# A change to a kernel

A Trainium2 kernel in Tile for eight cores. Each change is traced through the code before it is run; then its result is given, and at the end why.

## The inputs

From the reference program:

~~~python
kernel_name = 'mk_prb_d2_jaxref_r4_18b752'
~~~

The reference program's inputs, by name, type and shape, before any split over the cores:

~~~text
L0_attn_x: bfloat16 [8, 512, 256]
L0_attn_W_DKV: bfloat16 [256, 64]
L0_attn_W_UK: bfloat16 [64, 256]
L0_attn_W_UV: bfloat16 [64, 256]
L0_attn_W_UQ: bfloat16 [256, 256]
L0_attn_W_O: bfloat16 [256, 256]
L0_ffn_w1_w: bfloat16 [1024, 256]
L0_ffn_w1_s: bfloat16 [1024]
L0_ffn_w2_w: bfloat16 [1024, 256]
L0_ffn_w2_s: bfloat16 [1024]
L0_ffn_h1_w: bfloat16 [1024, 1024]
L0_ffn_h1_s: bfloat16 [1024]
L0_ffn_h2_w: bfloat16 [1024, 1024]
L0_ffn_h2_s: bfloat16 [1024]
L0_ffn_w3_w: bfloat16 [256, 1024]
L0_ffn_w3_s: bfloat16 [256]
L1_attn_Wqkv: bfloat16 [768, 256]
L1_attn_Wout: bfloat16 [256, 256]
L1_attn_Wpos: bfloat16 [16, 4]
L1_attn_coeffs: bfloat16 [4, 101]
L1_ffn_controller: bfloat16 [256, 16, 4]
L1_ffn_f1: bfloat16 [256, 16, 4, 64]
L1_ffn_f2: bfloat16 [16, 4, 64, 256]
L1_ffn_bias: bfloat16 [16, 4, 64]
~~~

## The kernel

This version passes the check below. Parts that the changes do not touch are left out, as marked.

~~~python
import numpy as np
import ml_dtypes
import concourse.bass as bass
import concourse.tile as tile
from concourse import mybir
from concourse.replica_groups import get_cc_xor_peer_info
BF = mybir.dt.bfloat16
F32 = mybir.dt.float32
I32 = mybir.dt.int32
A = mybir.ActivationFunctionType
OP = mybir.AluOpType
AX = mybir.AxisListType
_SHIFT = 20.0
_SUM_MIN = 1e-25
_SUM_MAX = 1e30
_BIAS_MAX = 4.0
_BATCH = ("core_a", "core_b", "hbm")
def input_shard_spec():
    return {"L0_attn_x": (_BATCH, None, None)}
def _const_bf16():
    c = np.zeros((128, 128 + 128 + 1024 + 32), np.float32)
    p = np.arange(128)
    c[:, 0:128] = np.eye(128)
    c[:, 128:256] = (np.arange(128)[None, :] >= p[:, None])
    u = np.abs(np.arange(1024) - 511).astype(np.float32)
    idx = np.round((u / np.float32(511)) * np.float32(127))
    idx = np.clip(idx, 0, 127)
    c[:, 256:288] = (p[:, None] // 16 == np.arange(32)[None, :])
    c[:, 288:1312] = np.maximum(idx[None, :] - p[:, None], 0) * (p[:, None] < 101)
    return c.astype(ml_dtypes.bfloat16)
def _const_f32():
    p = np.arange(128)
    c = np.zeros((128, 24), np.float32)
    c[:, 0] = (p // 16) % 2 == 0
    c[:, 1] = (p // 16) % 2 == 1
    c[:, 2:18] = np.linspace(0.0, 1e-6, 16, dtype=np.float32)[None, :]
    for m in range(4):
        c[:, 18 + m] = (p // 16) % 4 == m
    c[:, 22] = p % 2 == 0
    c[:, 23] = 4.0 * (p % 2 == 1)
    return c
def kernel(tc: tile.TileContext, ins: dict, outs: list) -> None:
# ... lines 43 to 46 left out
    b_scr = nc.dram_tensor("b_scr", [16, 1024], F32)
    e_scr = nc.dram_tensor("e_scr", [16, 1024], BF)
    i_scr = nc.dram_tensor("i_scr", [32, 64, 256], BF)
# ... lines 50 to 56 left out
    ):
        with tc.block(schedule_with_timeline_sim=True):
            def load2(name, d, cols, eng=nc.sync):
                t = wp.tile([128, 2, cols], BF, name=name)
                eng.dma_start(t[:], d.rearrange("(a p) c -> p a c", p=128))
                return t
            def loadT(name, d, rows_, cols):
                t = wp.tile([128, cols // 128, rows_], BF, name=name)
                nc.sync.dma_start_transpose(t[:], d)
                return t
            warm = rp.tile([128, 512], BF, name="warm", tag="P", bufs=6)
            nc.vector.memset(warm[:], 0.0)
            wps = pmm.tile([128, 512], F32, name="mm", tag="mm")
            for _ in range(19):
                nc.tensor.matmul(wps[:], warm[:, 0:128], warm[:], start=True, stop=True)
            x_sb = ap.tile([128, 4, 256], BF, name="x_sb")
            nc.sync.dma_start(x_sb[:], ins["L0_attn_x"][:, :, :].rearrange("o (t p) d -> p (o t) d", p=128))
            ca = wp.tile([128, 288], BF, name="ca")
            nc.scalar.dma_start(ca[:], cb_d[:, 0:288])
            ident, causal, blk = ca[:, 0:128], ca[:, 128:256], ca[:, 256:288]
            cf = wp.tile([128, 24], F32, name="cf")
# ... lines 78 to 81 left out
            wuk = wp.tile([64, 256], BF, name="wuk")
            nc.scalar.dma_start(wuk[:], ins["L0_attn_W_UK"][:, :])
            wuv = wp.tile([64, 256], BF, name="wuv")
# ... lines 85 to 87 left out
            rows = wp.tile([64, 128], BF, name="rows")
# ... lines 89 to 93 left out
            coef = wp.tile([4, 101], BF, name="coef")
            nc.gpsimd.dma_start(coef[:], ins["L1_attn_coeffs"][:, :])
            wposT = wp.tile([4, 16], BF, name="wposT")
            nc.gpsimd.dma_start(wposT[:], ins["L1_attn_Wpos"][:, :].rearrange("h f -> f h"), allow_slow_non_contiguous=True)
            w3s = wp.tile([128, 256], BF, name="w3s")
            nc.gpsimd.dma_start(w3s[:], ins["L0_ffn_w3_s"][:].partition_broadcast(128))
            h1T = loadT("h1T", ins["L0_ffn_h1_w"][:, :], 1024, 1024)
            cm = wp.tile([128, 1024], BF, name="cm")
# ... lines 102 to 108 left out
            def mmt(shape, dt=F32):
                return pmm.tile(shape, dt, name="mm", tag="mm")
            nh = ap.tile([128, 4], F32, name="nh")
            nc.gpsimd.memset(nh[:], -0.5)
            def transpose4(src, dst, flipped=None):
                for c in range(2):
                    ps = mmt([128, 512], BF)
                    for t in range(4):
                        nc.tensor.transpose(ps[:, 128 * t : 128 * t + 128], src[:, t, 128 * c : 128 * c + 128], ident)
                    nc.vector.tensor_copy(dst[:, c, :], ps[:])
                    if flipped is not None:
                        nc.vector.tensor_copy(
                            flipped[:, c, :].rearrange("p (t k) -> p t k", t=4),
                            ps[:].rearrange("p (t k) -> p t k", t=4)[:, :, ::-1],
                        )
            rec = ap.tile([128, 128], F32, name="rec")
            cnt = ap.tile([128, 2], BF, name="cnt")
            def count_safe(layer):
                r = rec[:, 64 * layer : 64 * layer + 64]
                ok = rp.tile([128, 64], F32, name="ok", tag="ok", bufs=2)
                nc.vector.tensor_scalar(ok[:], r, 1.0 / _SUM_MAX, None, OP.is_ge)
                nc.vector.scalar_tensor_tensor(
                    ok[:], r, 1.0 / _SUM_MIN, ok[:], OP.is_le, OP.mult, accum_out=cnt[:, layer : layer + 1]
                )
            def unsafe_flag():
                ps = mmt([1, 1])
                nc.tensor.matmul(ps[:], cnt[:, 0:1], ones[:], start=True, stop=False)
                nc.tensor.matmul(ps[:], b_ok[:], ones[0:16, :], start=False, stop=False)
                nc.tensor.matmul(ps[:], cnt[:, 1:2], ones[:], start=False, stop=True)
                flag = ap.tile([1, 1], I32, name="flag")
                nc.vector.tensor_scalar(flag[:], ps[:], 2 * 8192 + 16 - 0.5, None, OP.is_lt)
                return flag
            def safe_attention(qT, keys, v_sb, ctx, causal_layer):
                band = wp.tile([128, 896], F32, name="band", tag="w1T")
                if causal_layer:
                    nc.gpsimd.memset(band[:, 0:384], 0.0)
                    nc.gpsimd.memset(band[:, 384:896], -1e30)
                    nc.vector.tensor_tensor(band[:, 384:512], causal, ident, OP.subtract)
                    nc.vector.tensor_scalar(band[:, 384:512], band[:, 384:512], -1e30, None, OP.mult)
                with tc.For_i(0, 4, 1) as qt:
                    qx = rp.tile([128, 2, 128], BF, name="qx", tag="t2", bufs=2)
                    nc.vector.tensor_copy(qx[:], qT[:, :, bass.ds(qt * 128, 128)])
                    for h in range(16):
                        c = h // 8
                        rows_, kx = keys(h)
                        if not causal_layer:
                            band = wp.tile([128, 896], F32, name="band", tag="w1T")
                            nc.sync.dma_start(band[:], bass.AP(b_scr, 1024 * h, [[1, 128], [1, 896]]))
                        sps = psc.tile([128, 2, 512], F32, name="sps", tag="sps")
                        nc.tensor.matmul(sps[:, 0, :], qx[rows_, c, :], kx, start=True, stop=True)
                        lgt = rp.tile([128, 512], F32, name="lgt", tag="th", bufs=2)
                        if causal_layer:
                            nc.vector.scalar_tensor_tensor(
                                lgt[:], sps[:, 0, :], 0.25, band[:, bass.ds(384 - qt * 128, 512)], OP.mult, OP.add
                            )
                        else:
                            for kt in range(4):
                                k_ = slice(128 * kt, 128 * kt + 128)
                                nc.vector.scalar_tensor_tensor(
                                    lgt[:, k_], sps[:, 0, k_], 0.25, band[:, bass.ds(384 - 128 * kt + qt * 128, 128)], OP.mult, OP.add
                                )
                        st = rp.tile([128, 4], F32, name="sst", tag="sst")
                        nc.vector.tensor_reduce(st[:, 0:1], lgt[:], AX.X, OP.max)
                        nc.vector.tensor_scalar(st[:, 1:2], st[:, 0:1], -1.0, None, OP.mult)
                        P = rp.tile([128, 512], BF, name="P", tag="P", bufs=6)
                        nc.scalar.activation(P[:], lgt[:], A.Exp, bias=st[:, 1:2], accum_out=st[:, 2:3])
                        nc.vector.reciprocal(st[:, 3:4], st[:, 2:3])
                        tps = mmt([128, 512], BF)
                        for kt in range(4):
                            nc.tensor.transpose(tps[:, 128 * kt : 128 * kt + 128], P[:, 128 * kt : 128 * kt + 128], ident)
                        PT = rp.tile([128, 512], BF, name="PT", tag="P", bufs=6)
                        nc.vector.tensor_copy(PT[:], tps[:])
                        ops = mmt([128, 16])
                        for kt in range(4):
                            nc.tensor.matmul(
                                ops[:], PT[:, 128 * kt : 128 * kt + 128], v_sb[:, kt, h, 0:16], start=kt == 0, stop=kt == 3
                            )
                        nc.vector.tensor_scalar(
                            ctx[:, bass.ds(qt, 1), 16 * h : 16 * h + 16].rearrange("p a d -> p (a d)"), ops[:], st[:, 3:4], None, OP.mult
                        )
            eps = wp.tile([128, 1], F32, name="eps")
            nc.gpsimd.memset(eps[:], 1e-5)
            shift = wp.tile([128, 1], F32, name="shift")
            nc.gpsimd.memset(shift[:], -_SHIFT)
            ones = wp.tile([128, 1], BF, name="ones")
            nc.gpsimd.memset(ones[:], 1.0)
            blkf = ap.tile([128, 8], F32, name="blkf")
            nc.vector.tensor_copy(blkf[:], blk[:, 0:8])
            sc = wp.tile([128, 64], F32, name="sc")
# ... lines 198 to 200 left out
            w1h = wp.tile([128, 8], F32, name="w1h")
            nc.vector.tensor_scalar(w1h[:], sc[:, 0:8], 0.5, None, OP.mult)
            s12 = wp.tile([128, 8], F32, name="s12")
            nc.vector.tensor_tensor(s12[:], w1h[:], sc[:, 8:16], OP.mult)
            h1s, h2s, ebias = sc[:, 16:24], sc[:, 24:32], sc[:, 32:64]
            xn0 = ap.tile([128, 4, 256], BF, name="xn0")
            xn0T = ap.tile([128, 2, 512], BF, name="xn0T")
            st0 = ap.tile([128, 4, 6], F32, name="st0")
            mv0 = ap.tile([128, 4, 2], F32, name="mv0")
            rs0 = ap.tile([128, 4], F32, name="rs0")
# ... lines 211 to 225 left out
            qT = ap.tile([128, 2, 512], BF, name="qT", bufs=2)
            kE = ap.tile([128, 2, 512], BF, name="kE")
            kO = ap.tile([128, 2, 512], BF, name="kO")
            v_sb = ap.tile([128, 4, 16, 17], BF, name="v_sb", bufs=2)
            nc.gpsimd.memset(v_sb[:, :, :, 16:17], 1.0)
            ckvT = ap.tile([64, 512], BF, name="ckvT")
# ... lines 232 to 235 left out
            def qk0(c):
                ps = mmt([128, 512])
                for a in range(2):
                    nc.tensor.matmul(ps[:], wuq[:, a, 128 * c : 128 * c + 128], xn0T[:, a, :], start=a == 0, stop=a == 1)
                nc.scalar.copy(qT[:, c, :], ps[:])
                ps = mmt([128, 512])
                nc.tensor.matmul(ps[:], wuk[:, 128 * c : 128 * c + 128], ckvT[:], start=True, stop=True)
                nc.scalar.activation(kE[:, c, :], ps[:], A.Copy, scale=maskE)
                nc.vector.tensor_scalar(kO[:, c, :], ps[:], maskO, None, OP.mult)
# ... lines 245 to 251 left out
            ctx = ap.tile([128, 4, 256], BF, name="ctx", bufs=2)
            def score(dst, qT, kx, rows_, c, kt, q0, W):
                nc.tensor.matmul(
                    dst, kx[rows_, c, 128 * kt : 128 * kt + 128], qT[rows_, c, q0 : q0 + W], start=True, stop=True
                )
            def keys0(h):
                r = 32 * (h % 8 // 2)
                return slice(r, r + 32), (kO if h % 2 else kE)[r : r + 32, h // 8, :]
            def pv(cps, P, v_sb, kt, q0, heads, g, qts, first, last):
                for n, i in enumerate(heads):
                    for qt in qts:
                        nc.tensor.matmul(
                            cps[:, qt, i, :],
                            P(n)[:, 128 * qt - q0 : 128 * qt - q0 + 128],
                            v_sb[:, kt, 4 * g + i, :],
                            start=first and n == 0 and qt == qts[0],
                            stop=last and n == len(heads) - 1 and qt == qts[-1],
                            skip_group_check=True,
                        )
            def scores4(qT, kE, kO, g, kt, q0, W):
                sps = psc.tile([128, 2, 2, 256], F32, name="sps", tag="sps")
                for par, kx in enumerate((kE, kO)):
                    for j in range(2):
                        r = 64 * (g % 2) + 32 * j
                        score(sps[:, j, par, 0:W], qT, kx, slice(r, r + 32), g // 2, kt, q0, W)
                P = rp.tile([128, 2, 2, 256], BF, name="P", tag="P", bufs=6)
                e = nc.scalar.activation(P[:, :, :, 0:W], sps[:, :, :, 0:W], A.Exp, bias=shift[:], scale=0.25)
                return P, e
            def scores2(qT, kx, g, kt, q0, W):
                sps = psc.tile([128, 2, 512], F32, name="sps", tag="sps")
                for j in range(2):
                    r = 64 * (g % 2) + 32 * j
                    score(sps[:, j, 0:W], qT, kx, slice(r, r + 32), g // 2, kt, q0, W)
                P = rp.tile([128, 2, 512], BF, name="P", tag="P", bufs=6)
                e = nc.scalar.activation(P[:, :, 0:W], sps[:, :, 0:W], A.Exp, bias=shift[:], scale=0.25)
                return P, e
            def behind(ins, other):
                tc.add_manual_dep(
                    ins.ins,
                    other.ins.name,
                    mybir.DependencyInfo(mybir.DependencyClass.NoSync, mybir.DependencyReason.DATA),
                    reason="order on the engine",
                )
            def finish_group(cps, g, rec, ctx):
                rg = rec[:, 16 * g : 16 * g + 16].rearrange("p (t r) -> p t r", t=4)
                nc.vector.reciprocal(rg, cps[:, :, :, 16])
                nc.vector.tensor_tensor(
                    ctx[:, :, 64 * g : 64 * g + 64].rearrange("p t (r d) -> p t r d", r=4),
                    cps[:, :, :, 0:16],
                    rg.unsqueeze(3).to_broadcast([128, 4, 4, 16]),
                    OP.mult,
                )
            state = {}
            def l0_front(g, kt):
                W = 512 - 128 * kt
                q0 = 128 * kt
                out_ = []
                if W <= 256:
                    P, e = scores4(qT, kE, kO, g, kt, q0, W)
                    diag = P[:, :, :, 0:128].rearrange("p j k q -> p (j k) q")
                    nc.vector.tensor_tensor(diag, diag, causal.unsqueeze(1).to_broadcast([128, 4, 128]), OP.mult)
                    out_.append((lambda n: P[:, n // 2, n % 2, :], range(4)))
                else:
                    for par, kx in enumerate((kE, kO)):
                        P, e = scores2(qT, kx, g, kt, q0, W)
                        diag = P[:, :, 0:128]
                        nc.vector.tensor_tensor(diag, diag, causal.unsqueeze(1).to_broadcast([128, 2, 128]), OP.mult)
                        out_.append((lambda n, P=P: P[:, n, :], (par, 2 + par)))
                state["exp"] = e
                return out_
            def l0_back(g, kt, parts):
                if kt == 0:
                    state["cps"] = pctx.tile([128, 4, 4, 17], F32, name="cps", tag="cps")
                for n, (P, heads) in enumerate(parts):
                    pv(state["cps"], P, v_sb, kt, 128 * kt, heads, g, range(kt, 4), kt == 0 and n == 0, kt == 3)
                if kt == 3:
                    finish_group(state["cps"], g, rec[:, 0:64], ctx)
            hT = ap.tile([128, 8, 512], BF, name="hT")
            u1 = ap.tile([128, 8, 512], BF, name="u1")
            g1 = u1
            g2 = ap.tile([128, 8, 512], BF, name="g2", tag="hT")
            def ffn_in(m):
                if m % 2:
                    pair = psc.tile([128, 2, 512], F32, name="sps", tag="sps")
                    pa, pb = pair[:, 0, :], pair[:, 1, :]
                else:
                    pa, pb = mmt([128, 512])[:], mmt([128, 512])[:]
                for w, p_ in ((w1T, pa), (w2T, pb)):
                    for a in range(2):
                        nc.tensor.matmul(p_, w[:, a, 128 * m : 128 * m + 128], xn0T[:, a, :], start=a == 0, stop=a == 1)
                th = rp.tile([128, 512], F32, name="th", tag="th", bufs=2)
                nc.scalar.activation(th[:], pa, A.Tanh, scale=w1h[:, m : m + 1])
                t2 = rp.tile([128, 512], F32, name="t2", tag="t2", bufs=2)
                nc.vector.scalar_tensor_tensor(t2[:], th[:], 1.0, pa, OP.add, OP.mult)
                nc.vector.scalar_tensor_tensor(hT[:, m, :], pb, s12[:, m : m + 1], t2[:], OP.mult, OP.mult)
            def ffn_h1(m):
                ps = mmt([128, 512])
                for a in range(8):
                    nc.tensor.matmul(ps[:], h1T[:, a, 128 * m : 128 * m + 128], hT[:, a, :], start=a == 0, stop=a == 7)
                nc.vector.tensor_scalar(u1[:, m, :], ps[:], h1s[:, m : m + 1], None, OP.mult)
            b_ok = wp.tile([16, 1], BF, name="b_ok")
            E = wp.tile([128, 16, 896], BF, name="E")
            At = wp.tile([101, 16], BF, name="At")
            e_sb = ap.tile([16, 1024], BF, name="e_sb", tag="xn1F")
            def bias_rows(i):
                psb = mmt([16, 512])
                nc.tensor.matmul(psb[:], At[:], cm[0:101, 512 * i : 512 * i + 512], start=True, stop=True)
                return psb
            def position_bias():
                psA = mmt([101, 16])
                nc.tensor.matmul(psA[:], coef[:], wposT[:], start=True, stop=True)
                nc.vector.tensor_scalar(At[:], psA[:], 1.0 / 127.0, None, OP.mult)
                lim = wp.tile([16, 2], F32, name="lim")
                for i in range(2):
                    ps = bias_rows(i)
                    e_ = e_sb[:, 512 * i : 512 * i + 512]
                    nc.vector.tensor_reduce(lim[:, i : i + 1], ps[:], AX.X, OP.max, apply_absolute_value=True)
                    tb = rp.tile([16, 512], BF, name="tb", tag="tb", bufs=1)
                    nc.scalar.activation(e_, ps[:], A.Exp)
                    nc.vector.tensor_scalar(tb[:], ps[:], cf[0:16, 23:24], None, OP.mult)
                    nc.vector.scalar_tensor_tensor(e_, e_, cf[0:16, 22:23], tb[:], OP.mult, OP.add)
                nc.vector.tensor_scalar(lim[:, 1:2], lim[:, 1:2], _BIAS_MAX, None, OP.is_le)
                nc.vector.scalar_tensor_tensor(b_ok[:], lim[:, 0:1], _BIAS_MAX, lim[:, 1:2], OP.is_le, OP.mult)
                nc.sync.dma_start(e_scr[:, :], e_sb[:])
                nc.sync.dma_start(E[:], bass.AP(e_scr, 0, [[1, 128], [1024, 16], [1, 896]]))
            def store_bias():
                b_sb = ap.tile([16, 1024], F32, name="b_sb", tag="x1")
                for i in range(2):
                    nc.vector.tensor_copy(b_sb[:, 512 * i : 512 * i + 512], bias_rows(i)[:])
                nc.sync.dma_start(b_scr[:, :], b_sb[:])
            def load_f1():
                return load2("f1", ins["L1_ffn_f1"][:, :, :, :].rearrange("d e s f -> d (e s f)"), 4096)
            f1_fast = load_f1()
            f2 = wp.tile([128, 32, 256], BF, name="f2")
# ... lines 386 to 388 left out
            wqk = wp.tile([128, 2, 512], BF, name="wqk")
# ... lines 390 to 397 left out
            quads = [(g, kt) for g in range(4) for kt in range(4)]
            parts = {}
            for m in range(8):
                ffn_in(m)
                if m == 1:
                    parts[0] = l0_front(*quads[0])
                if m == 3:
                    qk0(1)
                if m == 5:
                    parts[1] = l0_front(*quads[1])
                    l0_back(*quads[0], parts[0])
            for i in range(2, 17):
                if i < 16:
                    parts[i] = l0_front(*quads[i])
                l0_back(*quads[i - 1], parts[i - 1])
                if i >= 4 and i % 2 == 0:
                    ffn_h1(i // 2 - 2)
                if i == 4:
# ... lines 416 to 421 left out
            def turn_ctx(ctx):
                ctxT = ap.tile([128, 2, 512], BF, name="ctxT")
                transpose4(ctx, ctxT)
                return ctxT
            def ffn_h2(hf, ms):
                cols = slice(256 * hf, 256 * hf + 256)
                for m in ms:
                    ps = mmt([128, 256])
                    for a in range(8):
                        nc.tensor.matmul(ps[:], h2T[:, a, 128 * m : 128 * m + 128], g1[:, a, cols], start=a == 0, stop=a == 7)
                    state["gelu"] = nc.scalar.activation(g2[:, m, cols], ps[:], A.Gelu, scale=h2s[:, m : m + 1])
            class Layer1:
                def __init__(self, ctxT, f1):
                    self.ctxT, self.f1 = ctxT, f1
                    self.x1 = ap.tile([128, 4, 256], F32, name="x1")
                    self.xn1 = ap.tile([128, 4, 256], BF, name="xn1")
                    self.xn1T = ap.tile([128, 2, 512], BF, name="xn1T", tag="xn0T")
                    self.xn1F = ap.tile([128, 2, 512], BF, name="xn1F", tag="xn1F")
                    self.st = ap.tile([128, 4, 6], F32, name="st1")
                    self.mv = ap.tile([128, 4, 2], F32, name="mv1")
                    self.rs = ap.tile([128, 4], F32, name="rs1")
                    self.qT = ap.tile([128, 2, 512], BF, name="qT", bufs=2)
                    self.kM = ap.tile([128, 4, 2, 512], BF, name="kM")
                    self.v = ap.tile([128, 4, 16, 17], BF, name="v_sb", bufs=2)
                    nc.gpsimd.memset(self.v[:, :, :, 16:17], 1.0)
                    self.ctx = ap.tile([128, 4, 256], BF, name="ctx", bufs=2)
                    self.lg = ap.tile([64, 32, 16], F32, name="lg")
                    self.mx = ap.tile([64, 32], F32, name="mx")
                    self.perm = ap.tile([64, 512], BF, name="perm")
                    self.permT = ap.tile([128, 4, 64], BF, name="permT")
                    self.R = wp.tile([128, 4, 8, 64], BF, name="R", tag="w1T")
                    self.S = wp.tile([128, 4, 4, 128], BF, name="S", tag="w2T")
                    self.selT = None
                def norm(self, hf):
                    x1, xn1, st, mv, rs = self.x1, self.xn1, self.st, self.mv, self.rs
                    pr = mmt([128, 2, 256])
                    for i in range(2):
                        t = 2 * hf + i
                        ts_ = slice(128 * t, 128 * t + 128)
                        ps = pr[:, i, :]
                        for c in range(2):
                            nc.tensor.matmul(
                                ps, self.ctxT[:, c, ts_], wo[:, c, :], start=c == 0 and i == 0, stop=False, skip_group_check=True
                            )
                        for a in range(8):
                            nc.tensor.matmul(
                                ps, g2[:, a, ts_], w3x[:, a, :], start=False, stop=a == 7 and i == 1, skip_group_check=True
                            )
                        nc.vector.tensor_tensor(x1[:, t, :], ps, x_sb[:, t, :], OP.add)
                        nc.vector.bn_stats(st[:, t, :], x1[:, t, :])
                        nc.vector.bn_aggr(mv[:, t, :], st[:, t, :])
                        nc.vector.tensor_scalar(rs[:, t : t + 1], mv[:, t, 1:2], 1e-5, None, OP.add)
                        nc.gpsimd.tensor_tensor(rs[:, t : t + 1], rs[:, t : t + 1], nh[:, 0:1], OP.pow)
                        nc.vector.tensor_scalar(
                            xn1[:, t, :], x1[:, t, :], mv[:, t, 0:1], rs[:, t : t + 1], OP.subtract, OP.mult
                        )
                def turn(self, hf):
                    for i in range(2):
                        t = 2 * hf + i
                        ts_ = slice(128 * t, 128 * t + 128)
                        tp = mmt([128, 2, 128], BF)
                        for c in range(2):
                            nc.tensor.transpose(tp[:, c, :], self.xn1[:, t, 128 * c : 128 * c + 128], ident)
                        nc.scalar.copy(self.xn1T[:, :, ts_], tp[:])
                        nc.vector.tensor_copy(self.xn1F[:, :, ts_], tp[:, :, ::-1])
                def keys(self, h):
                    r = 64 * (h % 4 // 2)
                    return slice(r, r + 64), self.kM[r : r + 64, 2 * (h % 8 // 4) + h % 2, h // 8, :]
                def qkv(self, hf):
                    cols = slice(256 * hf, 256 * hf + 256)
                    for c in range(2):
                        ps = mmt([128, 2, 256])
                        for which in (1, 0):
                            o = 256 * which + 128 * c
                            for a in range(2):
                                nc.tensor.matmul(
                                    ps[:, which, :],
                                    wqk[:, a, o : o + 128],
                                    self.xn1T[:, a, cols],
                                    start=a == 0,
                                    stop=a == 1,
                                )
                        kT = rp.tile([128, 256], BF, name="kT", tag="kT", bufs=2)
                        nc.vector.tensor_copy(
                            kT[:].rearrange("p (t k) -> p t k", t=2), ps[:, 1, :].rearrange("p (t k) -> p t k", t=2)[:, :, ::-1]
                        )
                        for m in range(4):
                            nc.vector.tensor_scalar(self.kM[:, m, c, cols], kT[:], cf[:, 18 + m : 19 + m], None, OP.mult)
                        nc.scalar.copy(self.qT[:, c, cols], ps[:, 0, :])
                    ps = mmt([128, 2, 256])
                    for i in range(2):
                        t = 2 * hf + i
                        for a in range(2):
                            nc.tensor.matmul(
                                ps[:, i, :], self.xn1F[:, a, 128 * t : 128 * t + 128], wqkvT[:, a, 512:768], start=a == 0, stop=a == 1
                            )
                    nc.vector.tensor_copy(
                        self.v[:, 2 * hf : 2 * hf + 2, :, 0:16], ps[:].rearrange("p t (h d) -> p t h d", h=16)
                    )
                def choose(self, hf):
                    gs = slice(16 * hf, 16 * hf + 16)
                    lg, mx, perm, permT, R, S = self.lg, self.mx, self.perm, self.permT, self.R, self.S
                    ps = mmt([64, 256])
                    for a in range(2):
                        nc.tensor.matmul(
                            ps[:], ctrl[:, a, :], self.xn1T[:, a, 256 * hf : 256 * hf + 256], start=a == 0, stop=a == 1
                        )
                    nc.vector.tensor_tensor(
                        lg[:, gs, :],
                        ps[:].rearrange("e (g t) -> e g t", t=16),
                        cf[0:64, 2:18].unsqueeze(1).to_broadcast([64, 16, 16]),
                        OP.add,
                    )
                    nc.vector.tensor_reduce(mx[:, gs], lg[:, gs, :], AX.X, OP.max)
                    nc.vector.tensor_tensor(
                        perm[:, 256 * hf : 256 * hf + 256].rearrange("e (g t) -> e g t", t=16),
                        lg[:, gs, :],
                        mx[:, gs].unsqueeze(2).to_broadcast([64, 16, 16]),
                        OP.is_equal,
                    )
                    t2_ = slice(2 * hf, 2 * hf + 2)
                    psP = mmt([128, 2, 64], BF)
                    for i in range(2):
                        t = 2 * hf + i
                        nc.tensor.transpose(psP[:, i, :], perm[:, 128 * t : 128 * t + 128], ident[0:64, 0:64])
                    nc.vector.tensor_copy(permT[:, t2_, :], psP[:])
                    for g in range(8):
                        op = nc.gpsimd.tensor_scalar(
                            R[:, t2_, g, :], permT[:, t2_, :], blkf[:, g : g + 1], 0.0, OP.mult, OP.add
                        )
                    return op
                def gather(self, hf):
                    if self.selT is None:
                        self.selT = ap.tile([128, 2, 64, 32], BF, name="selT", tag="u1")
                    for t in (2 * hf, 2 * hf + 1):
                        for c in range(2):
                            ps = mmt([128, 8, 64])
                            nc.tensor.matmul(
                                ps[:], self.xn1[:, t, 128 * c : 128 * c + 128], self.R[:, t, :, :], start=True, stop=True
                            )
                            nc.vector.tensor_copy(
                                self.selT[:, c, :, 8 * t : 8 * t + 8], ps[:].rearrange("p g e -> p e g")
                            )
                    for t in (2 * hf, 2 * hf + 1):
                        ps = mmt([128, 4, 128], BF)
                        for q in range(4):
                            nc.tensor.transpose(
                                ps[:, q, :], self.R[:, t, 2 * q : 2 * q + 2, :].rearrange("p g e -> p (g e)"), ident
                            )
                        nc.vector.tensor_copy(self.S[:, t, :, :], ps[:])
                def experts_in(self, b):
                    if b == 0:
                        self.innerT = ap.tile([128, 32, 32], BF, name="innerT")
                    if b >= 0:
                        ps = mmt([128, 16, 32])
                        for pr in range(16):
                            for half in range(2):
                                es = 2 * (16 * b + pr) + half
                                for a in range(2):
                                    nc.tensor.matmul(
                                        ps[64 * half : 64 * half + 64, pr, :],
                                        self.f1[:, a, 64 * es : 64 * es + 64],
                                        self.selT[:, a, es, :],
                                        start=a == 0,
                                        stop=a == 1,
                                    )
                        tmp = rp.tile([128, 16, 32], BF, name="itmp", tag="itmp", bufs=2)
                        nc.vector.tensor_tensor(
                            tmp[:], ps[:], ebias[:, 16 * b : 16 * b + 16].unsqueeze(2).to_broadcast([128, 16, 32]), OP.add
                        )
                        nc.vector.tensor_scalar(self.innerT[:, 16 * b : 16 * b + 16, :], tmp[:], 0.0, None, OP.max)
                def experts_out(self, cp):
                    if cp == 0:
                        self.inter = ap.tile([128, 8, 2, 256], BF, name="inter", tag="u1")
                    inter = self.inter
                    if cp >= 0:
                        pst = [mmt([128, 2, 256]) for _ in range(2)]
                        for c2 in range(2):
                            for j in range(4):
                                for half in range(2):
                                    pr = 4 * (2 * cp + c2) + j
                                    nc.tensor.matmul(
                                        pst[half][32 * j : 32 * j + 32, c2, :],
                                        self.innerT[64 * half : 64 * half + 64, pr, :],
                                        f2[64 * half : 64 * half + 64, pr, :],
                                        start=True,
                                        stop=True,
                                        skip_group_check=True,
                                    )
                        for half in range(2):
                            nc.vector.tensor_copy(inter[:, 2 * cp : 2 * cp + 2, half, :], pst[half][:])
                    if cp % 2 == 0:
                        return
                    if cp == 1:
                        self.inter2 = wp.tile([128, 16, 256], BF, name="inter2", tag="f1")
                    hf = cp // 2
                    iv = i_scr[:, :, :].rearrange("g (c j h) d -> j g c h d", c=8, j=4)
                    for j in range(4):
                        nc.sync.dma_start(iv[j, :, 4 * hf : 4 * hf + 4], inter[32 * j : 32 * j + 32, 4 * hf : 4 * hf + 4, :, :])
                    for gp in range(2):
                        p0 = 64 * gp + 32 * hf
                        nc.sync.dma_start(
                            self.inter2[p0 : p0 + 32, :, :],
                            i_scr[:, :, :].rearrange("(n a) e d -> a e n d", a=2)[gp, 32 * hf : 32 * hf + 32],
                        )
                def scatter(self, h):
                    if h == 0:
                        self.ctxT = ap.tile([128, 2, 512], BF, name="ctxT")
                        self.fin = [mmt([128, 2, 256]) for _ in range(2)]
                    for t in (2 * h, 2 * h + 1):
                        for q in range(4):
                            nc.tensor.matmul(
                                self.fin[t // 2][:, t % 2, :],
                                self.S[:, t, q, :],
                                self.inter2[:, 4 * t + q, :],
                                start=t % 2 == 0 and q == 0,
                                stop=False,
                                skip_group_check=True,
                            )
                def out_project(self, c):
                    ps = mmt([128, 512], BF)
                    for t in range(4):
                        nc.tensor.transpose(ps[:, 128 * t : 128 * t + 128], self.ctx[:, t, 128 * c : 128 * c + 128], ident)
                    nc.vector.tensor_copy(self.ctxT[:, c, :], ps[:])
                    for t in range(4):
                        nc.tensor.matmul(
                            self.fin[t // 2][:, t % 2, :],
                            self.ctxT[:, c, 128 * t : 128 * t + 128],
                            woutT[:, c, :],
                            start=False,
                            stop=c == 1 and t % 2 == 1,
                            skip_group_check=True,
                        )
                def result(self):
                    for t in range(2):
                        nc.vector.tensor_tensor(
                            res[:, 2 * t : 2 * t + 2, :], self.fin[t][:], self.x1[:, 2 * t : 2 * t + 2, :], OP.add
                        )
                def scored(self, dst, g, kt, q0, W, pars, after=None):
                    sps = psc.tile([128, 2, len(pars), W], F32, name="sps", tag="sps")
                    off = 384 - 128 * kt + q0
                    for n, par in enumerate(pars):
                        for j in range(2):
                            rows_, kx = self.keys(4 * g + 2 * j + par)
                            nc.tensor.matmul(
                                sps[:, j, n, :],
                                kx[:, 128 * kt : 128 * kt + 128],
                                self.qT[rows_, g // 2, q0 : q0 + W],
                                start=n == 0,
                                stop=par == 0,
                                skip_group_check=True,
                            )
                    if 1 in pars:
                        for j in range(2):
                            nc.tensor.matmul(
                                sps[:, j, 0, :],
                                ident,
                                E[:, 4 * g + 2 * j + 1, off : off + W],
                                start=False,
                                stop=True,
                                skip_group_check=True,
                            )
                    e = nc.scalar.activation(dst, sps[:, :, ::-1, :], A.Exp, bias=shift[:], scale=0.25)
                    if after is not None:
                        behind(e, after)
                    if 0 in pars:
                        d0 = dst[:, :, 0, :]
                        nc.vector.tensor_tensor(d0, d0, E[:, 4 * g : 4 * g + 3 : 2, off : off + W], OP.mult)
                def early(self, g, kt, after):
                    self.scored(
                        paa[:, g, kt, :, :].rearrange("p (j a) q -> p j a q", j=2), g, kt, 0, 256, (1, 0), after
                    )
                def front(self, g, kt):
                    if kt < 2:
                        P = rp.tile([128, 2, 2, 256], BF, name="P", tag="P", bufs=6)
                        self.scored(P[:], g, kt, 256, 256, (1, 0))
                        return [(lambda n: P[:, n // 2, n % 2, :], range(4))]
                    out_ = []
                    for par in (0, 1):
                        P = rp.tile([128, 2, 1, 512], BF, name="P", tag="P", bufs=6)
                        self.scored(P[:], g, kt, 0, 512, (par,))
                        out_.append((lambda n, P=P: P[:, n, 0, :], (par, 2 + par)))
                    return out_
                def back(self, g, kt, parts):
                    if kt == 0:
                        self.cps = pctx.tile([128, 4, 4, 17], F32, name="cps", tag="cps")
                        for k in range(2):
                            pv(self.cps, lambda n: paa[:, g, k, n, :], self.v, k, 0, range(4), g, range(2), k == 0, False)
                    for P, heads in parts:
                        if kt < 2:
                            pv(self.cps, P, self.v, kt, 256, heads, g, range(2, 4), False, False)
                        else:
                            pv(self.cps, P, self.v, kt, 0, heads, g, range(4), False, kt == 3)
                    if kt == 3:
                        finish_group(self.cps, g, rec[:, 64:128], self.ctx)
            res = ap.tile([128, 4, 256], BF, name="res", tag="xn0")
            paa = wp.tile([128, 4, 2, 4, 256], BF, name="paa", tag="h1T")
            l1 = Layer1(turn_ctx(ctx), f1_fast)
            ffn_h2(0, range(8))
            l1.norm(0)
# ... lines 722 to 734 left out
            l1.qkv(1)
            l1.early(2, 0, last_gelu)
            l1.early(2, 1, last_gelu)
            pool_op = l1.choose(1)
            l1.early(3, 0, last_gelu)
            l1.early(3, 1, last_gelu)
            units = [(g, kt) for g in range(4) for kt in range(4)]
            between = {
                0: [lambda: l1.gather(0)],
                1: [lambda: l1.gather(1)],
                2: [lambda: l1.experts_in(0)],
                3: [lambda: l1.experts_in(1)],
                4: [lambda: l1.experts_out(0)],
                5: [lambda: l1.experts_out(1)],
                6: [lambda: l1.experts_out(2)],
                7: [lambda: l1.experts_out(3)],
                14: [lambda: l1.scatter(0), lambda: l1.scatter(1)],
                15: [lambda: l1.out_project(0)],
            }
            for i in range(17):
                if i < 16:
                    parts[i] = l1.front(*units[i])
                if i:
                    l1.back(*units[i - 1], parts[i - 1])
                for step in between.get(i, ()):
                    step()
            l1.out_project(1)
            l1.result()
            count_safe(1)
            flag = unsafe_flag()
            every = wp.tile([128, 4, 8, 256], BF, name="every", tag="h2T")
            for t in range(4):
# ... lines 767 to 769 left out
        with tc.If(unsafe > 0, preferred_fallthrough_block=False):
            ctx_s = ap.tile([128, 4, 256], BF, name="ctx", bufs=2)
            safe_attention(qT, keys0, v_sb, ctx_s, True)
            store_bias()
            again = Layer1(turn_ctx(ctx_s), load_f1())
            for hf in range(2):
                again.norm(hf)
                again.turn(hf)
                again.qkv(hf)
                again.choose(hf)
                again.gather(hf)
            safe_attention(again.qT, again.keys, again.v, again.ctx, False)
            for b in range(2):
                again.experts_in(b)
            for cp in range(4):
                again.experts_out(cp)
            for h in range(2):
                again.scatter(h)
            for c in range(2):
                again.out_project(c)
            again.result()
        lands = [every[:, t, :, :] for t in range(4)]
        with tc.collective(replica_groups=[list(range(8))], shared_outs=[every[:]], sems=4) as cc:
            for arm in tc.SwitchCoreId([mybir.EngineType.Pool]):
                rank = arm.logical % 8
                base = arm.logical - rank
                if rank:
                    to = get_cc_xor_peer_info(arm.logical, rank, node_id_4=arm.node_id_4)
                    for t in range(4):
# ... lines 799 to 805 left out
                        )
                else:
                    cc.wait_entry_barrier(synchronizes=[every[:]])
                    total = sum(
# ... lines 810 to 818 left out
~~~

## The check

Each version is built for the chip and then run in the instruction-level simulator with its race detector on. The run must end, and the outputs must be finite and agree with the reference within bounds. A version can fail by a data race, a semaphore race, a deadlock, NaN or inf, wrong values, a read of memory that it has not written, or a refusal by the build. The simulator fills memory that was never written with NaN and refuses most reads of bytes that still belong to an earlier tile. Tile gives a tile its slot at its first write; tiles of one tag take their slots in the order in which the code first writes them, while other ready work may be reordered; a deadlock over slots is found when the kernel is built.

## Change 1, to the kernel above

~~~diff
--- before.py
+++ after.py
@@ -550,41 +550,37 @@
                             R[:, t2_, g, :], permT[:, t2_, :], blkf[:, g : g + 1], 0.0, OP.mult, OP.add
                         )
                     return op
-                def gather(self, hf):
+                def gather(self, t, c):
                     if self.selT is None:
                         self.selT = ap.tile([128, 2, 64, 32], BF, name="selT", tag="u1")
-                    for t in (2 * hf, 2 * hf + 1):
-                        for c in range(2):
-                            ps = mmt([128, 8, 64])
-                            nc.tensor.matmul(
-                                ps[:], self.xn1[:, t, 128 * c : 128 * c + 128], self.R[:, t, :, :], start=True, stop=True
-                            )
-                            nc.vector.tensor_copy(
-                                self.selT[:, c, :, 8 * t : 8 * t + 8], ps[:].rearrange("p g e -> p e g")
-                            )
-                    for t in (2 * hf, 2 * hf + 1):
-                        ps = mmt([128, 4, 128], BF)
-                        for q in range(4):
-                            nc.tensor.transpose(
-                                ps[:, q, :], self.R[:, t, 2 * q : 2 * q + 2, :].rearrange("p g e -> p (g e)"), ident
-                            )
-                        nc.vector.tensor_copy(self.S[:, t, :, :], ps[:])
-                def experts_in(self, b):
-                    if b == 0:
+                    ps = mmt([128, 8, 64])
+                    nc.tensor.matmul(ps[:], self.xn1[:, t, 128 * c : 128 * c + 128], self.R[:, t, :, :], start=True, stop=True)
+                    nc.vector.tensor_copy(self.selT[:, c, :, 8 * t : 8 * t + 8], ps[:].rearrange("p g e -> p e g"))
+                def spread(self, t):
+                    ps = mmt([128, 4, 128], BF)
+                    for q in range(4):
+                        nc.tensor.transpose(
+                            ps[:, q, :], self.R[:, t, 2 * q : 2 * q + 2, :].rearrange("p g e -> p (g e)"), ident
+                        )
+                    nc.vector.tensor_copy(self.S[:, t, :, :], ps[:])
+                def experts_in(self, b, q):
+                    if b == 0 and q == 0:
                         self.innerT = ap.tile([128, 32, 32], BF, name="innerT")
-                    if b >= 0:
-                        ps = mmt([128, 16, 32])
-                        for pr in range(16):
-                            for half in range(2):
-                                es = 2 * (16 * b + pr) + half
-                                for a in range(2):
-                                    nc.tensor.matmul(
-                                        ps[64 * half : 64 * half + 64, pr, :],
-                                        self.f1[:, a, 64 * es : 64 * es + 64],
-                                        self.selT[:, a, es, :],
-                                        start=a == 0,
-                                        stop=a == 1,
-                                    )
+                    if q == 0:
+                        self.pin = mmt([128, 16, 32])
+                    ps = self.pin
+                    for pr in range(4 * q, 4 * q + 4):
+                        for half in range(2):
+                            es = 2 * (16 * b + pr) + half
+                            for a in range(2):
+                                nc.tensor.matmul(
+                                    ps[64 * half : 64 * half + 64, pr, :],
+                                    self.f1[:, a, 64 * es : 64 * es + 64],
+                                    self.selT[:, a, es, :],
+                                    start=a == 0,
+                                    stop=a == 1,
+                                )
+                    if q == 3:
                         tmp = rp.tile([128, 16, 32], BF, name="itmp", tag="itmp", bufs=2)
                         nc.vector.tensor_tensor(
                             tmp[:], ps[:], ebias[:, 16 * b : 16 * b + 16].unsqueeze(2).to_broadcast([128, 16, 32]), OP.add
@@ -624,20 +620,31 @@
                             self.inter2[p0 : p0 + 32, :, :],
                             i_scr[:, :, :].rearrange("(n a) e d -> a e n d", a=2)[gp, 32 * hf : 32 * hf + 32],
                         )
-                def scatter(self, h):
-                    if h == 0:
+                def moe_steps(self):
+                    for hf in range(2):
+                        for t in (2 * hf, 2 * hf + 1):
+                            for c in range(2):
+                                yield lambda t=t, c=c: self.gather(t, c)
+                    for b in range(2):
+                        for q in range(4):
+                            yield lambda b=b, q=q: self.experts_in(b, q)
+                    for cp in range(4):
+                        yield lambda cp=cp: self.experts_out(cp)
+                    for t in range(4):
+                        yield lambda t=t: self.spread(t)
+                def scatter(self, t):
+                    if t == 0:
                         self.ctxT = ap.tile([128, 2, 512], BF, name="ctxT")
                         self.fin = [mmt([128, 2, 256]) for _ in range(2)]
-                    for t in (2 * h, 2 * h + 1):
-                        for q in range(4):
-                            nc.tensor.matmul(
-                                self.fin[t // 2][:, t % 2, :],
-                                self.S[:, t, q, :],
-                                self.inter2[:, 4 * t + q, :],
-                                start=t % 2 == 0 and q == 0,
-                                stop=False,
-                                skip_group_check=True,
-                            )
+                    for q in range(4):
+                        nc.tensor.matmul(
+                            self.fin[t // 2][:, t % 2, :],
+                            self.S[:, t, q, :],
+                            self.inter2[:, 4 * t + q, :],
+                            start=t % 2 == 0 and q == 0,
+                            stop=False,
+                            skip_group_check=True,
+                        )
                 def out_project(self, c):
                     ps = mmt([128, 512], BF)
                     for t in range(4):
@@ -691,28 +698,24 @@
                     self.scored(
                         paa[:, g, kt, :, :].rearrange("p (j a) q -> p j a q", j=2), g, kt, 0, 256, (1, 0), after
                     )
-                def front(self, g, kt):
+                def front(self, g, kt, par):
                     if kt < 2:
                         P = rp.tile([128, 2, 2, 256], BF, name="P", tag="P", bufs=6)
                         self.scored(P[:], g, kt, 256, 256, (1, 0))
-                        return [(lambda n: P[:, n // 2, n % 2, :], range(4))]
-                    out_ = []
-                    for par in (0, 1):
-                        P = rp.tile([128, 2, 1, 512], BF, name="P", tag="P", bufs=6)
-                        self.scored(P[:], g, kt, 0, 512, (par,))
-                        out_.append((lambda n, P=P: P[:, n, 0, :], (par, 2 + par)))
-                    return out_
-                def back(self, g, kt, parts):
+                        return lambda n: P[:, n // 2, n % 2, :]
+                    P = rp.tile([128, 2, 1, 512], BF, name="P", tag="P", bufs=6)
+                    self.scored(P[:], g, kt, 0, 512, (par,))
+                    return lambda n: P[:, n, 0, :]
+                def back(self, g, kt, par, P):
                     if kt == 0:
                         self.cps = pctx.tile([128, 4, 4, 17], F32, name="cps", tag="cps")
                         for k in range(2):
                             pv(self.cps, lambda n: paa[:, g, k, n, :], self.v, k, 0, range(4), g, range(2), k == 0, False)
-                    for P, heads in parts:
-                        if kt < 2:
-                            pv(self.cps, P, self.v, kt, 256, heads, g, range(2, 4), False, False)
-                        else:
-                            pv(self.cps, P, self.v, kt, 0, heads, g, range(4), False, kt == 3)
-                    if kt == 3:
+                    if kt < 2:
+                        pv(self.cps, P, self.v, kt, 256, range(4), g, range(2, 4), False, False)
+                    else:
+                        pv(self.cps, P, self.v, kt, 0, (par, 2 + par), g, range(4), False, kt == 3 and par == 1)
+                    if kt == 3 and par == 1:
                         finish_group(self.cps, g, rec[:, 64:128], self.ctx)
             res = ap.tile([128, 4, 256], BF, name="res", tag="xn0")
             paa = wp.tile([128, 4, 2, 4, 256], BF, name="paa", tag="h1T")
@@ -738,26 +741,20 @@
             pool_op = l1.choose(1)
             l1.early(3, 0, last_gelu)
             l1.early(3, 1, last_gelu)
-            units = [(g, kt) for g in range(4) for kt in range(4)]
-            between = {
-                0: [lambda: l1.gather(0)],
-                1: [lambda: l1.gather(1)],
-                2: [lambda: l1.experts_in(0)],
-                3: [lambda: l1.experts_in(1)],
-                4: [lambda: l1.experts_out(0)],
-                5: [lambda: l1.experts_out(1)],
-                6: [lambda: l1.experts_out(2)],
-                7: [lambda: l1.experts_out(3)],
-                14: [lambda: l1.scatter(0), lambda: l1.scatter(1)],
-                15: [lambda: l1.out_project(0)],
-            }
-            for i in range(17):
-                if i < 16:
-                    parts[i] = l1.front(*units[i])
+            units = [(g, kt, par) for g in range(4) for kt in range(4) for par in (1, 0)[: 1 + kt // 2][::-1]]
+            steps = l1.moe_steps()
+            for i, u in enumerate(units):
+                parts[u] = l1.front(*u)
                 if i:
-                    l1.back(*units[i - 1], parts[i - 1])
-                for step in between.get(i, ()):
-                    step()
+                    l1.back(*units[i - 1], parts[units[i - 1]])
+                for _ in range(2 if i < 10 else 1):
+                    step = next(steps, None)
+                    if step:
+                        step()
+            for t in range(4):
+                l1.scatter(t)
+            l1.out_project(0)
+            l1.back(*units[-1], parts[units[-1]])
             l1.out_project(1)
             l1.result()
             count_safe(1)
@@ -777,14 +774,11 @@
                 again.turn(hf)
                 again.qkv(hf)
                 again.choose(hf)
-                again.gather(hf)
             safe_attention(again.qT, again.keys, again.v, again.ctx, False)
-            for b in range(2):
-                again.experts_in(b)
-            for cp in range(4):
-                again.experts_out(cp)
-            for h in range(2):
-                again.scatter(h)
+            for step in again.moe_steps():
+                step()
+            for t in range(4):
+                again.scatter(t)
             for c in range(2):
                 again.out_project(c)
             again.result()
~~~

### Trace

1. Hunks in diff order.
   - `gather(t, c)`: one matmul into one mm tile, then a copy into selT (tag u1).
   - `spread(t)`: the R transposes and the copy into S, split out of gather.
   - `experts_in(b, q)`: the mm tile `self.pin` is held over four calls; innerT is written at q 3.
   - `moe_steps`: a generator over gather, experts_in, experts_out and spread.
   - `scatter(t)`: one token tile per call; fin (two mm tiles) and ctxT are made at t 0.
   - `front`/`back`: a `par` argument, with one P per call.
   - Main loop: new `units`, steps taken from the generator, scatter and out_project(0) after it, then the last back.
   - Fallback under `tc.If`: `again.gather(hf)` leaves the hf loop, and all moe_steps run after the second `safe_attention`.

2. The units list. For kt 0 and 1, `(1, 0)[:1][::-1]` is (1,). For kt 2 and 3, `(1, 0)[:2][::-1]` is (0, 1). That is 6 per g and 24 in all. A kt<2 unit uses pars (1, 0) inside front and heads range(4) inside back, so its par value is unused there. At kt 3 the order is par 0, then par 1, so `stop` and `finish_group` at `par == 1` come last. The closures capture the P local to each call, so late binding does no harm.

3. Step count. moe_steps yields 8 gathers + 8 experts_in + 4 experts_out + 4 spreads = 24. Trips 0 to 9 take 20 of them and trips 10 to 13 take the four spreads. Trip 0 runs gather(0,0) and gather(0,1); trip 3 ends the gathers; trips 4 to 7 run experts_in; trips 8 and 9 run experts_out(0..3). From trip 14 `next(steps, None)` gives None and `if step:` skips it. Every step has been issued before the first scatter.

4. Does main-path selT clash with inter, both of tag u1? selT is last read in experts_in(1,3), at trip 7. inter is first written in experts_out(0), at trip 8, and depends on innerT. inter2 (tag f1) is first written at experts_out(1), after the last f1 read at trip 7. Both reuses therefore follow the old tile's readers in code order.

5. pin over four calls. It is [128,16,32] F32 = 2048 B, one bank. Between its four calls the loop issues front (the psc pool) and back (the pctx pool), which draw no mm slot, and the four calls sit in trips 4–5 and 6–7. Each (pr, half) pair is finished before the next start. The Trainium skill's page on PSUM says a `first_mm` clears bits, not data, over the bank and the quadrants written, so finished columns stay. This holds.

6. Tail of the main path. scatter(0..3) opens two fin banks, with start at t 0 and t 2, q 0 only. In each bank the t%2 == 1 half finds its bits cleared and overwrites. out_project(0) reads ctx columns 0:128, which are groups 0 and 1 and were finished in the loop. The delayed last back finishes group 3, columns 192:256, before out_project(1) reads them. mm demand is fin 2 + 1, as in the old tail, where scatter was followed by out_project.

7. Main-path R and S. R (tag w1T) is last read in spread(3) at trip 13. The next w1T tile in code order is the causal `band` inside the If. S is written by the spreads at trips 10 to 13 and read by scatter afterwards. Nothing here waits in a circle.

8. Fallback: which tags does the moved block keep alive across `safe_attention`? `again.choose(hf)` writes `R[:, t2_, g, :]`, and R is `wp.tile([128, 4, 8, 64], BF, name="R", tag="w1T")`. Before the change, both reads of R (the gather matmul and the S transposes) came in the hf loop, ahead of `safe_attention(again.qT, ...)`. Now both come only in `for step in again.moe_steps()`, after it.

9. What does the second `safe_attention` take? With causal_layer False, the loop body runs `band = wp.tile([128, 896], F32, name="band", tag="w1T")` and then `nc.sync.dma_start(band[:], ...)`. That is a first write to a w1T tile, 16 times per trip of `tc.For_i(0, 4, 1)`. At h 0 the slot is owed by R, whose accessors include gather(0,0) after the loop.

10. Could wp give w1T two slots? The pool line is left out, but a sum of printed tiles bears on it. In bytes per partition: E 16·896·2 = 28672; f1 (inter2 is 8192, the loaded f1 is 2·4096·2) 16384; f2 16384; paa on h1T 16384; `every` on h2T 16384; w1T 4096; S on w2T 4096; cm 2048; wqk 2048. These total 106496. Doubled, that is 212992 = 208 KiB, which is all the skill's SBUF page calls usable, before ca, w3s, wuk and the entire ap and rp pools. No `bufs` is passed on any w1T tile, so one slot it is.

11. Could the scheduler move the gathers ahead of the band write? gather and spread need only xn1 and R, so no data holds them back. They are traced after a runtime `For_i`, however, while band's write lies inside its body, and the loop's back edge is a barrier by default. Tiles of one tag are first written in code order, and gather and spread first write mm tiles as the loop body does, so they cannot issue before the loop's mm tiles are first written. The first trip needs band's slot, band needs R released, and R's release needs gather and spread after the loop. The cycle is closed.

12. Does it matter that the If is not taken for ordinary inputs? Slots are assigned for the code of both paths while building, and the branch value is known only on the chip. The cycle is therefore met at the build whatever the data.

13. The causal call in the fallback: its band is last read before `again` is made, and again.R is first written in choose, after that loop. That order is open. S (tag w2T) is not used by `safe_attention`, and again.selT is now first written after it, so u1 adds no wait. w1T is the only tag whose slot is waited for in the circle.

14. Weighing. The main path traces clean: step order, pin's lifetime, fin and the late back all close. In the fallback, R stays live in the single w1T slot across a loop that must write band into that slot. This holds on every schedule and comes before any simulation. The forecast is a slot deadlock found by the build. ffn_in is printed and untouched apart from lines outside this tag cycle.

Verdict before the run: it deadlocks (chance of passing: 4 in 100).

### Result

The version deadlocked.

~~~text
concourse.bass_interp.DeadlockException: Deadlock detected!
Tile band_2690 (needed by I-2676, BassTileLoopBlock from kernel.py::148) is waiting for a slot of tag 'w1T' of pool 'wts' (bufs=1); all of that tag's slots are held by R_2491.
If the tiles on a line above must be live at the same time, raise bufs= for their tag or give some of them another tag.
Core 0, ins I-3140, InstMatmult from kernel.py::557 deadlocked waiting for instruction I-3133, InstMatmult from kernel.py::183 to start in instruction I-3140
Core 0, ins I-3141, InstTensorCopy from kernel.py::558 deadlocked waiting for instruction I-3140, InstMatmult from kernel.py::557 to complete in instruction I-3141
Core 0, ins I-3141, InstTensorCopy from kernel.py::558 deadlocked waiting for instruction I-3133, InstMatmult from kernel.py::183 to start in instruction I-3141
Core 0, ins I-3143, InstMatmult from kernel.py::557 deadlocked waiting for instruction I-3140, InstMatmult from kernel.py::557 to start in instruction I-3143
Core 0, ins I-3144, InstTensorCopy from kernel.py::558 deadlocked waiting for instruction I-3143, InstMatmult from kernel.py::557 to complete in instruction I-3144
Core 0, ins I-3146, InstMatmult from kernel.py::557 deadlocked waiting for instruction I-3143, InstMatmult from kernel.py::557 to start in instruction I-3146
Core 0, ins I-3149, InstMatmult from kernel.py::557 deadlocked waiting for instruction I-3146, InstMa
~~~

## Trying a fix

Step 11 found this, from steps 8 and 9: band_2690 of loop block I-2676 wants the one w1T slot, held by R_2491, whose gather matmul I-3140 follows the loop. The message is cut. The repair must place every read of R before safe_attention; moving the moe_steps loop does so.

~~~diff
--- before.py
+++ after.py
@@ -775,7 +775,7 @@
                 again.qkv(hf)
                 again.choose(hf)
-            safe_attention(again.qT, again.keys, again.v, again.ctx, False)
             for step in again.moe_steps():
                 step()
+            safe_attention(again.qT, again.keys, again.v, again.ctx, False)
             for t in range(4):
                 again.scatter(t)
~~~

All 8 gathers and 4 spreads now end before the loop's first band, so R can leave w1T. The steps need xn1, R, f1 and f2, none of which the second attention writes. Only S, inter2 and older tiles cross the loop, on tags w2T and f1 that it does not use; pin has been read. No tile is added. The remaining risk is a second fault in the split main loop, whose order and 24 steps recount cleanly. Chance of passing: 90 in 100.

The patched version passed the check.

The run confirms that the patched version builds and passes; it was not run on a chip. The patch cures the fault and keeps the split steps. It also puts `experts_in` and `experts_out` ahead of the second attention, which `R` does not need, and gives up the fallback's later place for them. "The repair must place every read of R before safe_attention" is too strong: the message also offers to "give some of them another tag".

## Why change 1 failed

A slot is freed only after all accessors of its tile, and here the gathers cannot run before the loop's body, since both first write tiles of tag mm and tiles of one tag are first written in code order. The first comes from how Tile works, the second from the order within tag mm; the single slot comes from the message. In the passing kernel `again.gather(hf)` in the hf loop protected these lines: both reads of `R` stood ahead of the second `safe_attention`. Whether the check's inputs enter the fallback arm is not shown.

On a chip. The build stops while the instructions are being ordered, so no program exists and nothing reaches a chip.

The trace in hindsight. The forecast of the trace was right, and by the real cause. Steps 8, 9 and 11 decided it.

Step 10's sum recounts to 106496 bytes, doubled 212992, or 208 KiB. It inferred the single slot without the left-out pool line; `bufs=1` in the message settles that. The message also settles the doubt in step 11 about hoisting the gathers, since it shows the first gather matmul held behind the loop's matmul. Step 13's remark that w1T is the only tag whose slot is waited for fits the message, whose one line about slots names only w1T. The pass of the patched version alone would not show it, since the patch moves the accesses to the other tags as well.

To carry over. When consumers of a tile are moved past a call, list every tag which that call first writes, loop bodies and rarely taken arms included. Where such a tag has a single slot, as w1T here, check that no tile still accessed after the call holds it. Where the call runs a runtime loop that first writes tiles of a tag, such as mm here, work behind it that first writes a tile of the same tag cannot be moved ahead to release one.
